# A change to a kernel

A Trainium2 kernel in raw Bass. Each change is traced through the code before it is run; then its result is given, and at the end why.

## The inputs

From the reference program:

~~~python
kernel_name = 'mk_adj_preln_d1_adj_r2_df2ebb'
_drawn_inputs = setup_inputs
def setup_inputs(seed: int=0):
    np.random.seed(seed)
    _w = jnp.asarray
    def _rec_inputs():
        import jax
        import jax.numpy as jnp
        _gk = jax.random.key(seed)
        x = -0.0001538 + 1 * jax.random.normal(jax.random.fold_in(_gk, 1), (32, 256, 384), jnp.float32)
        _a = jax.random.bernoulli(jax.random.fold_in(_gk, 2), 0.0625, (32, 256, 256))
        _a = jnp.logical_or(_a, jnp.eye(256, dtype=bool))
        adj = _a
        return (x, adj)
    x, adj = _rec_inputs()
    def _L0_gnn_setup():
        import jax, jax.numpy as jnp
        import numpy as np
        B, S, H = (4, 1024, 384)
        NUM_HEADS = 6
        HEAD_SIZE = H // NUM_HEADS
        NEG = -9000000000000000.0
        def _heads(x):
            b, s, _ = x.shape
            return x.reshape(b, s, NUM_HEADS, HEAD_SIZE).transpose(0, 2, 1, 3)
        key = jax.random.key(seed)
        ks = jax.random.split(key, 10)
        seq_inputs = jax.random.normal(ks[0], (B, S, H), dtype=jnp.float32)
        gm = jax.random.randint(ks[1], (B, S, S), 0, 2) > 0
        graph_mask = gm | jnp.eye(S, dtype=bool)[None]
        sc = 1.0 / np.sqrt(H)
        Wq = jax.random.normal(ks[2], (H, H), dtype=jnp.float32) * sc
        bq = jnp.zeros((H,), dtype=jnp.float32)
        Wk = jax.random.normal(ks[3], (H, H), dtype=jnp.float32) * sc
        bk = jnp.zeros((H,), dtype=jnp.float32)
        Wv = jax.random.normal(ks[4], (H, H), dtype=jnp.float32) * sc
        bv = jnp.zeros((H,), dtype=jnp.float32)
        Wf = jax.random.normal(ks[5], (H, H), dtype=jnp.float32) * sc
        bf = jnp.zeros((H,), dtype=jnp.float32)
        return {'seq_inputs': seq_inputs, 'Wq': Wq, 'bq': bq, 'Wk': Wk, 'bk': bk, 'Wv': Wv, 'bv': bv, 'Wf': Wf, 'bf': bf, 'graph_mask': graph_mask}
    _L0_gnn_all = _L0_gnn_setup()
    _L0_gnn_in = {k: v for k, v in _L0_gnn_all.items() if k in ('Wq', 'bq', 'Wk', 'bk', 'Wv', 'bv', 'Wf', 'bf')}
    del _L0_gnn_all
    return {'x': x, 'adj': adj, 'L0_gnn_Wq': _L0_gnn_in['Wq'], 'L0_gnn_bq': _L0_gnn_in['bq'], 'L0_gnn_Wk': _L0_gnn_in['Wk'], 'L0_gnn_bk': _L0_gnn_in['bk'], 'L0_gnn_Wv': _L0_gnn_in['Wv'], 'L0_gnn_bv': _L0_gnn_in['bv'], 'L0_gnn_Wf': _L0_gnn_in['Wf'], 'L0_gnn_bf': _L0_gnn_in['bf']}
def setup_inputs(seed=0):
    import zlib
    import numpy as np
    out = dict(_drawn_inputs(seed))
    spreads = {'L0_gnn_bq': (0.0, 0.8),
     'L0_gnn_bk': (0.0, 0.8),
     'L0_gnn_bv': (0.0, 0.1),
     'L0_gnn_bf': (0.0, 0.1)}
    factors = {}
    for name, (base, spread) in spreads.items():
        noise = np.random.default_rng([zlib.crc32(name.encode()), seed]).standard_normal(out[name].shape)
        drawn = base * np.exp(spread * noise) if base else spread * noise
        out[name] = jnp.asarray(drawn.astype(out[name].dtype))
    for name, factor in factors.items():
        out[name] = (out[name] * factor).astype(out[name].dtype)
    return out
~~~

## The kernel

This version passes the check below. Parts that the changes do not touch are left out, as marked.

~~~python
import math
from contextlib import ExitStack
import concourse.bass as bass
from concourse import mybir
F32 = mybir.dt.float32
F16 = mybir.dt.float16
I32 = mybir.dt.int32
ALU = mybir.AluOpType
ACT = mybir.ActivationFunctionType
AX_X = mybir.AxisListType.X
P = 128
HEADS = 6
# ... lines 13 to 21 left out
EXPONENT = 0x7F800000
WARM_UPS = 22
WARM_UPS_MORE = 14
FAR = 3.0e38
RING = 4
def gnn_attention(nc, x, adj, Wq, bq, Wk, bk, Wv, bv, Wf, bf, out):
    B, S, H = x.shape
    D = H // HEADS
    C = H // P
# ... lines 31 to 37 stand in the diff
    with ctx:
        def sb(name, shape, dt):
            return ctx.enter_context(nc.sbuf_tensor(name, shape, dt))
        def bank(name):
            return ctx.enter_context(nc.psum_tensor(name, [P, 512], F32))
        def sem(name):
            return ctx.enter_context(nc.semaphore(name))
        w_raw = sb("w_raw", [P, 4, C, H], F32)
        w_hi = sb("w_hi", [P, 4, C, H], F16)
        w_lo = sb("w_lo", [P, 4, C, H], F16)
# ... lines 48 to 51 left out
        bf_row = sb("bf_row", [1, H], F32)
        ones_row = sb("ones_row", [1, P], F32)
        bf_full = sb("bf_full", [P, H], F32)
# ... lines 55 to 72 left out
        x_in = [sb(f"x_in{p}", [P, QT, H], F32) for p in range(RING)]
        adj_in = [sb(f"adj_in{p}", [P, QT, S], adj.dtype) for p in range(2)]
        residual = [sb(f"residual{p}", [P, QT, H], F32) for p in range(RING)]
        mask = [sb(f"mask{p}", [P, QT, S], F32) for p in range(2)]
# ... lines 77 to 81 left out
        normed = sb("normed", [P, QT, H], F32)
        h_rows = sb("h_rows", [P, 2, C, QT, P], F16)
        h_cols = [sb(f"h_cols{p}", [P, 2, C, S], F16) for p in range(2)]
        qk32 = [sb(f"qk32_{j}", [P, 2, S], F32) for j in range(C)]
        split = [[sb(f"split{p}_{j}", [P, 4, S], F16) for j in range(C)] for p in range(2)]
        v_hi = [sb(f"v_hi{p}", [P, QT, HEADS, V1], F16) for p in range(2)]
        v_lo = [sb(f"v_lo{p}", [P, QT, HEADS, D], F16) for p in range(2)]
        logits = [sb(f"logits{u}", [P, 2, S], F32) for u in range(3)]
        least = [sb(f"least{u}", [P, 2], F32) for u in range(3)]
        raised = [sb(f"raised{u}", [P, 2], F32) for u in range(3)]
        probs = [sb(f"probs{u}", [P, 2, S], F32) for u in range(3)]
        p_rows = [sb(f"p_rows{u}", [P, 2, 2, S], F16) for u in range(UNITS)]
        p_cols = [sb(f"p_cols{u}", [P, 2, 2, QT, P], F16) for u in range(UNITS)]
        inv_sum = [sb(f"inv_sum{t}", [P, HEADS], F32) for t in range(QT)]
        context = [sb(f"context{t}", [P, HEADS, D], F32) for t in range(QT)]
# ... lines 97 to 110 stand in the diff
        adj_loaded = [sem(f"adj_loaded{p}") for p in range(2)]
        p_placed = [sem(f"p_placed{u}") for u in range(UNITS)]
        out_stored = [sem(f"out_stored{t}") for t in range(QT)]
        dve_chain = sem("dve_chain")
        pool_const = sem("pool_const")
        peak_ready = sem("peak_ready")
        peaks_spread = sem("peaks_spread")
        peaks_joined = sem("peaks_joined")
        pool_chain = sem("pool_chain")
# ... lines 120 to 136 left out
        h_hi_ready = sem("h_hi_ready")
        h_lo_ready = sem("h_lo_ready")
        h_placed = sem("h_placed")
        qk_ready = sem("qk_ready")
        qk32_ready = sem("qk32_ready")
        qk_hi_ready = sem("qk_hi_ready")
        qk_lo_ready = sem("qk_lo_ready")
        v_ready = sem("v_ready")
# ... lines 145 to 150 stand in the diff
        p_hi_ready = sem("p_hi_ready")
        p_lo_ready = sem("p_lo_ready")
        pt_ready = sem("pt_ready")
        pt_hi_ready = sem("pt_hi_ready")
        pt_lo_ready = sem("pt_lo_ready")
        ctx_ready = sem("ctx_ready")
        inv_ready = sem("inv_ready")
        context_ready = sem("context_ready")
        ct_ready = sem("ct_ready")
        ct_hi_ready = sem("ct_hi_ready")
        ct_lo_ready = sem("ct_lo_ready")
        out_ready = sem("out_ready")
        result_ready = sem("result_ready")
        class Batch:
            def __init__(self, k):
                self.k, self.parity, self.slot = k, k % 2, k % RING
            def __add__(self, n):
                return Batch(self.k + n)
            def exists(self):
                return 0 <= self.k < B
            def count(self, per, extra=0):
                return self.k * per + extra
            def dma_count(self, buffers):
                return (self.k // buffers + 1) * 16
        def wait(eng, s, value):
# ... lines 176 to 190 stand in the diff
        def cycles(cycle):
            for k in range(1, B - 1):
                cycle(Batch(k))
        x_v = x.rearrange("b (t p) h -> b p t h", p=P)
        adj_v = adj.rearrange("b (t p) k -> b p t k", p=P)
        out_v = out.rearrange("b (t p) h -> b t p h", p=P)
        block = ctx.enter_context(nc.Block())
        @block.sync
        def _(sp):
# ... lines 200 to 203 left out
            def store(b, t):
                wait(sp, result_ready, b.count(2, t + 1))
                sp.dma_start(out_v[b.k, t], result[t][:]).then_inc(out_stored[t], 16)
            def transpose_probs(b, u):
                wait(sp, p_lo_ready, b.count(UNITS, u + 1))
# ... lines 209 to 231 left out
            def cycle(b):
                here, before, front = b.exists(), (b + -1).exists(), (b + 1).exists()
                if before:
                    transpose_probs(b + -1, 4)
                if (b + -2).exists():
                    store(b + -2, 0)
                if before:
                    transpose_probs(b + -1, 5)
                if here:
                    transpose_probs(b, 0)
                if (b + -2).exists():
                    store(b + -2, 1)
                if here and (b + 4).exists():
                    wait(sp, residual_ready, b.count(2, 2))
                    load_x(b + 4)
                if here:
                    transpose_probs(b, 1)
                if (b + 2).exists():
                    transpose_h(b + 2)
                if here:
                    transpose_probs(b, 2)
                if (b + 3).exists() and front:
                    wait(sp, mask_ready, (b + 1).count(2, 2))
                    load_adj(b + 3)
                if here:
# ... lines 257 to 267 left out
            def store_last(t):
                sp.wait_ge(result_ready, LAST.count(2, t + 1))
                sp.dma_start(out_v[LAST.k, t], normed[:, t]).then_inc(out_stored[t], 16)
            transpose_probs(PREV, 4)
            store(PREV + -1, 0)
            transpose_probs(PREV, 5)
            transpose_probs(LAST, 0)
            store(PREV + -1, 1)
            for u in (1, 2, 3):
                transpose_probs(LAST, u)
            store(PREV, 0)
            store(PREV, 1)
            store_last(0)
            store_last(1)
            for t in range(QT):
                sp.wait_ge(out_stored[t], 16 * (B + 1))
        @block.gpsimd
        def _(pool):
# ... lines 286 to 293 left out
            def make_mask(b):
                wait(pool, adj_loaded[b.parity], b.dma_count(2))
                wait(pool, logits_ready, (b + -1).count(2 * UNITS, 0))
# ... lines 297 to 303 left out
            def add_bias(b):
                wait(pool, x_loaded[b.slot], b.dma_count(RING))
                if (b + -RING).exists():
                    wait(pool, result_ready, (b + -RING).count(2, 2))
                for t in range(QT):
                    pool.tensor_tensor(residual[b.slot][:, t], x_in[b.slot][:, t], bf_full[:],
                                       ALU.add).then_inc(residual_ready, 1)
            def probs_lo(b, u):
                wait(pool, p_hi_ready, b.count(UNITS, u + 1))
                pool.tensor_tensor(p_rows[u][:, 1], probs[u % 3][:], p_rows[u][:, 0],
                                   ALU.subtract).then_inc(p_lo_ready, 1)
# ... lines 315 to 349 left out
            add_bias(Batch(0))
            probs_lo(Batch(0), 0)
            make_mask(Batch(1))
            probs_lo(Batch(0), 1)
            normalise(Batch(2))
            split_lo(Batch(1), 0)
            probs_lo(Batch(0), 2)
            split_lo(Batch(1), 1)
            probs_lo(Batch(0), 3)
            add_bias(Batch(1))
            probs_lo(Batch(0), 4)
            split_lo(Batch(1), 2)
            def cycle(b):
                here, before, front = b.exists(), (b + -1).exists(), (b + 1).exists()
                if before:
                    probs_lo(b + -1, 5)
                if (b + 2).exists():
                    normalise(b + 2)
                if here:
                    probs_lo(b, 0)
                if front:
# ... lines 371 to 386 stand in the diff
                    split_lo(b + 1, 2)
            cycles(cycle)
            def raise_last(u):
                pool.wait_ge(logits_ready, LAST.count(2 * UNITS, 2 * u + 2))
                pool.tensor_scalar(raised[u % 3][:], least[u % 3][:], P_RAISE, None, ALU.add).then_inc(raised_ready, 1)
            probs_lo(PREV, 5)
            raise_last(0)
            raise_last(1)
            probs_lo(LAST, 0)
            raise_last(2)
            probs_lo(LAST, 1)
            raise_last(3)
            probs_lo(LAST, 2)
            raise_last(4)
            probs_lo(LAST, 3)
            raise_last(5)
        @block.scalar
        def _(act):
            def exps(b, u):
                wait(act, p_lo_ready, b.count(UNITS, u - 2))
                wait(act, logits_ready, b.count(2 * UNITS, 2 * u + 2))
                act.activation(raised[u % 3][:], least[u % 3][:], ACT.Identity,
                               bias=p_raise[:, 0:1]).then_inc(raised_ready, 1)
                wait(act, raised_ready, b.count(UNITS, u + 1))
                for a in range(2):
                    act.activation(probs[u % 3][:, a], logits[u % 3][:, a], ACT.Exp,
                                   bias=raised[u % 3][:, a:a + 1], scale=-1.0).then_inc(probs_ready, 1)
            def probs_hi(b, u):
                wait(act, probs_ready, b.count(2 * UNITS, 2 * u + 2))
                act.activation(p_rows[u][:, 0], probs[u % 3][:], ACT.Copy).then_inc(p_hi_ready, 1)
            def h_hi_part(b):
                for n, (c0, c1, src) in enumerate(((0, 2, R_HT[0]), (2, 3, R_HT[1]))):
                    wait(act, ht_ready, b.count(2, n + 1))
                    act.activation(h_cols[b.parity][:, 0, c0:c1].rearrange("p c s -> p (c s)"),
                                   src[:, 0:(c1 - c0) * S], ACT.Relu).then_inc(h_hi_ready, 1)
# ... lines 422 to 427 left out
            def qk_full(b, j):
                wait(act, qk_ready, b.count(C, j + 1))
                for n in range(2):
                    act.activation(qk32[j][:, n], R_QK[j][:, n * S:(n + 1) * S], ACT.Identity,
                                   bias=qk_bias_s[:, n, j:j + 1], scale=qkv_ratio[:, n:n + 1])\
                       .then_inc(qk32_ready, 1)
            def v_hi_part(b, t):
                wait(act, v_ready, b.count(2, t + 1))
                act.activation(v_hi[b.parity][:, t, :, 0:D], R_V[t][:, 0:H].rearrange("p (h d) -> p h d", d=D),
# ... lines 437 to 443 stand in the diff
                               scale=w_scale(n)).then_inc(w_hi_ready, 1)
            def load_column(dst, src):
                act.dma_start(dst, src.rearrange("(c p) -> p c", p=P),
                              allow_slow_non_contiguous=True).then_inc(small_in, 16)
            load_column(qk_bias[:, 0], bq)
            load_column(qk_bias[:, 1], bk)
            load_column(bv_col[:], bv)
            act.dma_start(bf_row[:], bf.rearrange("(a n) -> a n", a=1)).then_inc(small_in, 16)
# ... lines 452 to 471 left out
            act.activation(bf_full[:], ctx_bank[:, 0:H], ACT.Copy).then_inc(bf_ready, 1)
            h_hi_part(Batch(1))
            exps(Batch(0), 0)
            probs_hi(Batch(0), 0)
            v_hi_part(Batch(0), 0)
            exps(Batch(0), 1)
            v_hi_part(Batch(0), 1)
            probs_hi(Batch(0), 1)
            qk_full(Batch(1), 0)
            exps(Batch(0), 2)
            probs_hi(Batch(0), 2)
            qk_full(Batch(1), 1)
            exps(Batch(0), 3)
            probs_hi(Batch(0), 3)
            qk_full(Batch(1), 2)
            h_hi_rows(Batch(2))
            exps(Batch(0), 4)
            probs_hi(Batch(0), 4)
            exps(Batch(0), 5)
            probs_hi(Batch(0), 5)
            v_hi_part(Batch(1), 0)
            act.wait_ge(scales_ready, 3)
            weights_hi(3)
            def cycle(b):
                here, before, front = b.exists(), (b + -1).exists(), (b + 1).exists()
                if here:
                    exps(b, 0)
                    probs_hi(b, 0)
                if here:
# ... lines 501 to 515 stand in the diff
                    exps(b, 3)
                    probs_hi(b, 3)
                if front:
                    qk_full(b + 1, 2)
                if here:
                    exps(b, 4)
                    probs_hi(b, 4)
                if before:
                    context_hi(b + -1, 1)
                if here:
                    exps(b, 5)
                    probs_hi(b, 5)
                if front:
                    v_hi_part(b + 1, 0)
            cycles(cycle)
            def exps_last(u):
                act.wait_ge(raised_ready, LAST.count(UNITS, u + 1))
                act.wait_ge(p_lo_ready, LAST.count(UNITS, u - 2))
                for a in range(2):
                    act.activation(probs[u % 3][:, a], logits[u % 3][:, a], ACT.Exp,
                                   bias=raised[u % 3][:, a:a + 1], scale=-1.0).then_inc(probs_ready, 1)
            def turned_hi(u, nth):
                act.wait_ge(pt_ready, nth)
                act.activation(p_cols[u][:, 0].rearrange("p a s q -> p (a s q)"), last_pt[u][:],
                               ACT.Copy).then_inc(pt_hi_ready, 1)
# ... lines 541 to 547 stand in the diff
            exps_last(1)
            probs_hi(LAST, 1)
            exps_last(2)
            probs_hi(LAST, 2)
            context_hi(PREV, 0)
            exps_last(3)
            probs_hi(LAST, 3)
            exps_last(4)
            exps_last(5)
            turned_hi(4, 1)
            context_hi(PREV, 1)
            turned_hi(5, 2)
            context_hi(LAST, 0)
            context_hi_last(UP_TO, 2)
            context_hi_last(FROM, 3)
        @block.vector
        def _(dve):
            chain = [0]
            def step(*instructions):
                for i in instructions:
                    i.then_inc(dve_chain, 1)
                chain[0] += len(instructions)
# ... lines 570 to 582 stand in the diff
                for n, (c0, c1, src) in enumerate(((0, 2, R_HT[0]), (2, 3, R_HT[1]))):
                    wait(dve, h_hi_ready, b.count(2, n + 1))
                    dve.scalar_tensor_tensor(
                        out=h_cols[b.parity][:, 1, c0:c1].rearrange("p c s -> p (c s)"), in0=src[:, 0:(c1 - c0) * S],
                        scalar=0.0, in1=h_cols[b.parity][:, 0, c0:c1].rearrange("p c s -> p (c s)"),
                        op0=ALU.max, op1=ALU.subtract).then_inc(h_lo_ready, 1)
            def h_lo_rows(b):
                for t in range(QT):
                    wait(dve, h_hi_ready, b.count(2, t + 1))
# ... lines 592 to 594 left out
            def qk_hi_part(b, j):
                wait(dve, qk32_ready, b.count(2 * C, 2 * j + 2))
                dve.tensor_copy(split[b.parity][j][:, 1:3], qk32[j][:]).then_inc(qk_hi_ready, 1)
            def v_lo_part(b, t):
                wait(dve, v_hi_ready, b.count(2, t + 1))
                dve.scalar_tensor_tensor(
                    out=v_lo[b.parity][:, t], in0=R_V[t][:, 0:H].rearrange("p (h d) -> p h d", d=D),
                    scalar=qkv_ratio[:, 2:3], in1=v_hi[b.parity][:, t, :, 0:D],
                    op0=ALU.mult, op1=ALU.subtract).then_inc(v_lo_ready, 1)
            def divide(b, t):
                wait(dve, ctx_ready, b.count(UNITS, C * (t + 1)))
                ctx_ps = ctx_of(b, t)
                dve.reciprocal(inv_sum[t][:], ctx_ps[:, :, D]).then_inc(inv_ready, 1)
                dve.wait_ge(inv_ready, b.count(2, t + 1))
                dve.tensor_tensor(context[t][:], ctx_ps[:, :, 0:D],
                                  inv_sum[t][:].unsqueeze(2).to_broadcast([P, HEADS, D]),
# ... lines 611 to 617 stand in the diff
                wait(dve, out_ready, b.count(2, t + 1))
                wait(dve, residual_ready, b.count(2, t + 1))
                wait(dve, out_stored[t], b.count(16, 16))
                dve.scalar_tensor_tensor(out=result[t][:], in0=out_of(b, t)[:, 0:H], scalar=out_unscale[:, 0:1],
                                         in1=residual[b.slot][:, t], op0=ALU.mult,
                                         op1=ALU.add).then_inc(result_ready, 1)
            def layer_stats(b, parts):
                if 0 in parts:
                    wait(dve, x_loaded[b.slot], b.dma_count(RING))
                for t in parts:
                    dve.bn_stats(out=stats[:, t], in_=x_in[b.slot][:, t]).then_inc(moments, 1)
# ... lines 629 to 647 left out
            def join_peaks(spread, cols, nth):
                dve.wait_ge(peaks_spread, nth)
                n = cols.stop - cols.start
                dve.tensor_reduce(peak_all[:, cols], spread[:, 0:n * P].rearrange("p (n q) -> p n q", n=n), AX_X,
                                  ALU.max).then_inc(peaks_joined, 1)
                dve.wait_ge(peaks_joined, nth)
            def weights_lo(n, nth, cols=slice(0, H)):
# ... lines 655 to 663 left out
            layer_stats(Batch(0), (0, 1))
# ... lines 665 to 676 left out
            join_peaks(peak_bank, slice(0, 4), 1)
            step(dve.tensor_scalar(qkv_bound[:, 0:2], peak_all[:, 0:2], LEAST, None, ALU.max),
                 dve.scalar_tensor_tensor(out=qkv_bound[:, 2:4], in0=peak_all[:, 0:2], scalar=float(H),
                                          in1=peak_all[:, 2:4], op0=ALU.mult, op1=ALU.add))
            step(dve.tensor_scalar(qkv_bound[:, 2:4], qkv_bound[:, 2:4], LEAST_QK, None, ALU.max))
            powers(slice(0, 4), qkv_bound, qkv_scale, qkv_unscale, 1)
# ... lines 683 to 686 left out
            layer_stats(Batch(1), (0,))
            qk_hi_part(Batch(0), 0)
            dve.wait_ge(w_in[2], 16)
            weight_peak(2, peak[:, 4:5]).then_inc(peak_ready, 1)
            qk_hi_part(Batch(0), 1)
            layer_stats(Batch(1), (1,))
            join_peaks(peak_bank, slice(4, 5), 2)
            step(dve.tensor_scalar(qkv_bound[:, 4:5], peak_all[:, 4:5], LEAST, None, ALU.max),
                 dve.tensor_scalar(qkv_bound[:, 5:6], peak_all[:, 4:5], float(H), LEAST, ALU.mult, ALU.max))
            powers(slice(4, 6), qkv_bound, qkv_scale, qkv_unscale, 2)
            layer_moments(Batch(1))
            step(dve.scalar_tensor_tensor(out=qkv_ratio[:, 2:3], in0=qkv_scale[:, 5:6], scalar=1.0 / H_SCALE,
                                          in1=qkv_unscale[:, 4:5], op0=ALU.mult, op1=ALU.mult))
# ... lines 700 to 706 stand in the diff
            mask_and_max(Batch(0), 0)
            mask_and_max(Batch(0), 1)
            h_lo_part(Batch(1))
            dve.wait_ge(w_in[3], 16)
            weight_peak(3, peak[:, 5:6]).then_inc(peak_ready, 1)
            v_lo_part(Batch(0), 0)
            mask_and_max(Batch(0), 2)
            v_lo_part(Batch(0), 1)
            layer_stats(Batch(2), (0, 1))
            layer_moments(Batch(2))
            mask_and_max(Batch(0), 3)
            qk_hi_part(Batch(1), 0)
            scale_output()
            mask_and_max(Batch(0), 4)
            qk_hi_part(Batch(1), 1)
            layer_stats(Batch(3), (0,))
            qk_hi_part(Batch(1), 2)
            mask_and_max(Batch(0), 5)
            h_lo_rows(Batch(2))
            layer_stats(Batch(3), (1,))
            layer_moments(Batch(3))
            def cycle(b):
                here, before, front = b.exists(), (b + -1).exists(), (b + 1).exists()
                if here:
                    mask_and_max(b, 0)
                if before:
                    divide(b + -1, 0)
                if here:
                    mask_and_max(b, 1)
# ... lines 736 to 751 stand in the diff
                    mask_and_max(b, 3)
                if before:
# ... lines 754 to 768 stand in the diff
                    finish(b + -1, 0)
                    context_lo(b + -1, 1)
            cycles(cycle)
            def turned_lo(u, nth):
                dve.wait_ge(pt_hi_ready, nth)
                dve.tensor_tensor(p_cols[u][:, 1].rearrange("p a s q -> p (a s q)"), last_pt[u][:],
                                  p_cols[u][:, 0].rearrange("p a s q -> p (a s q)"),
                                  ALU.subtract).then_inc(pt_lo_ready, 1)
            def divide_last(chunks, units, nth):
                h = slice(2 * chunks.start, 2 * chunks.stop)
                ctx_ps = ctx_of(LAST, 1)
                dve.wait_ge(ctx_ready, LAST.count(UNITS, units))
                dve.reciprocal(inv_sum[1][:, h], ctx_ps[:, h, D]).then_inc(inv_ready, 1)
                dve.wait_ge(inv_ready, LAST.count(2, nth))
                dve.tensor_tensor(context[1][:, h], ctx_ps[:, h, 0:D],
                                  inv_sum[1][:, h].unsqueeze(2).to_broadcast([P, h.stop - h.start, D]),
                                  ALU.mult).then_inc(context_ready, 1)
# ... lines 786 to 792 stand in the diff
                dve.wait_ge(out_ready, LAST.count(2, t + 1))
                dve.wait_ge(residual_ready, LAST.count(2, t + 1))
                dve.scalar_tensor_tensor(out=normed[:, t], in0=out_of(LAST, t)[:, 0:H], scalar=out_unscale[:, 0:1],
# ... lines 796 to 807 stand in the diff
            mask_and_max(LAST, 5)
            divide(PREV, 1)
            finish(PREV, 0)
            turned_lo(4, 1)
            context_lo(PREV, 1)
            divide(LAST, 0)
            turned_lo(5, 2)
            finish(PREV, 1)
            divide_last(UP_TO, 5, 2)
            context_lo(LAST, 0)
# ... lines 818 to 823 left out
        def _(pe):
# ... lines 825 to 828 left out
            def transpose_h(b):
                for t in range(QT):
                    wait(pe, norm_ready, b.count(2, t + 1))
                for n, (c0, c1, dst) in enumerate(((0, 2, R_HT[0]), (2, 3, R_HT[1]))):
                    for c in range(c0, c1):
                        for t in range(QT):
                            o = (c - c0) * S + t * P
                            mm = pe.transpose(dst[:, o:o + P], normed[:, t, c * P:(c + 1) * P], ident[:])
                    mm.then_inc(ht_ready, 1)
            def project_qk(b, j, parts=(0, 1)):
                if j == 0 and b.k < BY_PE:
                    wait(pe, h_lo_ready, b.count(2, 2))
                elif j == 0:
                    wait(pe, h_placed, (b.k - BY_PE + 1) * 16)
                if j == 0 and (b + -3).exists():
                    wait(pe, ct_lo_ready, (b + -3).count(2, 2))
                if j == 1 and (b + -1).exists():
                    wait(pe, v_lo_ready, (b + -1).count(2, 1))
                if j == 2 and (b + -1).exists():
                    wait(pe, v_lo_ready, (b + -1).count(2, 2))
                for n in parts:
                    if not (b + -1).exists():
                        pe.wait_ge(w_lo_ready, 2 * j + n + 1)
                    for c in range(C):
                        col = pair(j)
                        mm = three(R_QK[j][:, n * S:(n + 1) * S], w_hi[:, n, c, col], w_lo[:, n, c, col],
                                   h_cols[b.parity][:, 0, c], h_cols[b.parity][:, 1, c], c == 0, c == C - 1)
                if 1 in parts:
                    mm.then_inc(qk_ready, 1)
            def project_v(b, t, chunks=range(C)):
                if not (b + -1).exists():
                    pe.wait_ge(w_lo_ready, 7)
                    pe.wait_ge(ones_ready, 2)
                if 0 in chunks:
                    wait(pe, qk32_ready, b.count(2 * C, 4 + 2 * t))
                for c in chunks:
                    tok = slice(t * P, (t + 1) * P)
                    mm = three(R_V[t][:, 0:H], h_cols[b.parity][:, 0, c, tok], h_cols[b.parity][:, 1, c, tok],
# ... lines 867 to 886 stand in the diff
                ctx_ps = ctx_of(b, t)
                if b.k == B - 1 and u >= 4:
                    pe.wait_ge(pt_lo_ready, u - 3)
                else:
                    wait(pe, p_placed[u], b.count(16, 16))
                if u == 0:
                    wait(pe, v_lo_ready, b.count(2, 2))
                if b.k == B - 1 and u == C:
                    pe.wait_ge(context_ready, b.count(2, 0))
                elif j == 0 and b.k != B - 1:
                    wait(pe, context_ready, b.count(2, t))
                for a in range(2):
                    h = 2 * j + a
                    for s in range(QT):
                        hi, lo = p_cols[u][:, 0, a, s], p_cols[u][:, 1, a, s]
                        vh, vl = v_hi[b.parity][:, s, h], v_lo[b.parity][:, s, h]
                        pe.matmul(ctx_ps[:, h], hi, vh, start=(s == 0), stop=False)
                        pe.matmul(ctx_ps[:, h, 0:D], hi, vl, start=False, stop=False)
                        mm = pe.matmul(ctx_ps[:, h], lo, vh, start=False, stop=(s == QT - 1))
# ... lines 906 to 923 stand in the diff
                mm.then_inc(out_ready, 1)
            pe.wait_ge(dve_chain, 1)
            for _ in range(WARM_UPS):
                pe.matmul(ring[2][:, 0:P], zeros[:], zeros[:], start=True, stop=True)
            def spread_peaks(bank, cols):
                for n in range(cols.start, cols.stop):
                    o = (n - cols.start) * P
                    mm = pe.transpose(bank[:, o:o + P], peak[:, n:n + 1].to_broadcast([P, P]), ident[:])
                mm.then_inc(peaks_spread, 1)
            pe.wait_ge(pool_const, 5)
            transpose_h(Batch(0))
            pe.wait_ge(peak_ready, 4)
            spread_peaks(peak_bank, slice(0, 4))
            for _ in range(WARM_UPS_MORE):
                pe.matmul(ring[2][:, 0:P], zeros[:], zeros[:], start=True, stop=True)
            for j in range(C):
                project_qk(Batch(0), j)
# ... lines 941 to 947 stand in the diff
            pe.wait_ge(w_in[3], 16)
            for c in range(C):
                mm = pe.matmul(ctx_bank[:, 0:H], bv_wide[:, c], w_raw[:, 3, c], start=False, stop=(c == C - 1))
            mm.then_inc(bias_ps_ready, 1)
# ... lines 952 to 965 stand in the diff
            apply_probs(Batch(0), 1)
            project_v(Batch(1), 1)
# ... lines 968 to 975 stand in the diff
                    elif here:
                        apply_probs(b, u - LAG)
                attend(0)
                if (b + -2).exists():
                    project_out(b + -2, 1)
                attend(1)
                if front:
                    project_qk(b + 1, 0)
                attend(2)
                if before:
                    transpose_context(b + -1, 0)
                if front:
                    project_qk(b + 1, 1)
                attend(3)
                if front:
# ... lines 991 to 994 left out
                if before:
                    project_out(b + -1, 0)
                if front:
                    project_v(b + 1, 0, (0,))
                attend(5)
                if before:
                    transpose_context(b + -1, 1)
                if front:
                    project_v(b + 1, 0, (1, 2))
                    project_v(b + 1, 1)
            cycles(cycle)
            def turn_probs(u):
# ... lines 1007 to 1013 stand in the diff
                        o = (a * QT + n) * P
                        mm = pe.transpose(last_pt[u][:, o:o + P], probs[u % 3][:, a, n * P:(n + 1) * P], ident[:])
                mm.then_inc(pt_ready, 1)
# ... lines 1017 to 1041 stand in the diff
            transpose_context(PREV, 1)
            turn_probs(4)
            apply_probs(LAST, 1)
            turn_probs(5)
            apply_probs(LAST, 2)
            project_out(PREV, 1)
            transpose_context(LAST, 0)
            apply_probs(LAST, 3)
            apply_probs(LAST, 4)
# ... lines 1051 to 1073 left out
~~~

## The check

Each version is built for the chip and then run in the instruction-level simulator with its race detector on. The run must end, and the outputs must be finite and agree with the reference within bounds. A version can fail by a data race, a semaphore race, a deadlock, NaN or inf, wrong values, a read of memory that it has not written, or a refusal by the build. The simulator fills memory that was never written with NaN and refuses most reads of bytes that still belong to an earlier tile.

## Change 1, to the kernel above

~~~diff
--- before.py
+++ after.py
@@ -31,7 +31,7 @@
     QT = S // P
     V1 = D + 1
     UNITS = QT * C
-    GROUPS = UNITS // 2
+    GROUPS = UNITS // C
     LAG = 4
     assert D * 2 == P and QT == 2 and C == 3 and B % 2 == 0
     ctx = ExitStack()
@@ -97,14 +97,13 @@
         ct_hi = [sb(f"ct_hi{t}", [P, C, P], F16) for t in range(QT)]
         ct_lo = [sb(f"ct_lo{t}", [P, C, P], F16) for t in range(QT)]
         result = [sb(f"result{t}", [P, H], F32) for t in range(QT)]
-        score_bank = [bank("scores0"), bank("scores1")]
-        peak_bank = bank("peaks")
+        score_bank = [bank(f"scores{n}") for n in range(3)]
+        peak_bank = score_bank[2]
         ctx_bank = bank("ctx")
         ring = [bank(f"ring{n}") for n in range(4)]
         R_HT = ring[0:2]
         R_QK = [ring[0], ring[3], ring[2]]
         R_V = [ring[3], ring[2]]
-        R_CT = [ring[1], ring[0]]
         w_in = [sem(f"w_in{n}") for n in range(4)]
         small_in = sem("small_in")
         x_loaded = [sem(f"x_loaded{p}") for p in range(RING)]
@@ -145,6 +144,7 @@
         v_hi_ready = sem("v_hi_ready")
         v_lo_ready = sem("v_lo_ready")
         scores_ready = sem("scores_ready")
+        shared_bank_done = sem("shared_bank_done")
         logits_ready = sem("logits_ready")
         probs_ready = sem("probs_ready")
         raised_ready = sem("raised_ready")
@@ -176,15 +176,24 @@
             if value > 0:
                 eng.wait_ge(s, value)
         LAST, PREV = Batch(B - 1), Batch(B - 2)
-        last_pt = {4: ring[2], 5: score_bank[0]}
+        last_pt = {4: ring[2], 5: score_bank[2]}
         UP_TO, FROM = slice(0, 2), slice(2, 3)
+        def score_of(u, a):
+            n, column = ((1, 0), (2, 0), (0, 0), (2, S), (0, S), (1, S))[u % C * 2 + a]
+            return score_bank[n][:, column:column + S]
         def out_of(b, t):
-            return ring[3] if t == 1 and b.k >= B - 2 else ring[1]
+            return ring[2] if t == 1 and b.k == B - 1 else ring[1]
+        def ct_of(b, t):
+            return (score_bank[0] if b.k == B - 1 else ring[1]) if t == 0 else ring[0]
         def ctx_of(b, t):
-            bank = peak_bank if b.k == B - 1 and t == 0 else ctx_bank
+            bank = ring[3] if b.k == B - 1 and t == 0 else ctx_bank
             return bank[:, 0:HEADS * V1].rearrange("p (h d) -> p h d", h=HEADS)
         def pair(j):
             return slice(j * P, (j + 1) * P)
+        def scored(b, u):
+            if b.k == 0:
+                return (1, 1, 2, 3, 3, 3)[u]
+            return 3 + (b.k - 1) * GROUPS + u // C + 1
         def w_scale(n):
             return f_scale[:, 0:1] if n == 3 else qkv_scale[:, W_COL[n]:W_COL[n] + 1]
         BY_PE = 2
@@ -371,16 +380,14 @@
                     make_mask(b + 1)
                 if here:
                     probs_lo(b, 1)
+                    probs_lo(b, 2)
                 if front:
                     split_lo(b + 1, 0)
-                if here:
-                    probs_lo(b, 2)
+                    add_bias(b + 1)
                 if front:
                     split_lo(b + 1, 1)
                 if here:
                     probs_lo(b, 3)
-                if front:
-                    add_bias(b + 1)
                 if here:
                     probs_lo(b, 4)
                 if front:
@@ -437,7 +444,7 @@
                                ACT.Copy, scale=qkv_ratio[:, 2:3]).then_inc(v_hi_ready, 1)
             def context_hi(b, t):
                 wait(act, ct_ready, b.count(2, t + 1))
-                act.activation(ct_hi[t][:].rearrange("p c q -> p (c q)"), R_CT[t][:, 0:H],
+                act.activation(ct_hi[t][:].rearrange("p c q -> p (c q)"), ct_of(b, t)[:, 0:H],
                                ACT.Copy).then_inc(ct_hi_ready, 1)
             def weights_hi(n, cols=slice(0, H)):
                 act.activation(w_hi[:, n, :, cols], w_raw[:, n, :, cols], ACT.Copy,
@@ -501,15 +508,15 @@
                     v_hi_part(b, 1)
                     exps(b, 1)
                     probs_hi(b, 1)
+                if here:
+                    exps(b, 2)
+                    probs_hi(b, 2)
+                if before:
+                    context_hi(b + -1, 0)
                 if front:
                     qk_full(b + 1, 0)
                 if (b + 2).exists():
                     h_hi_rows(b + 2)
-                if before:
-                    context_hi(b + -1, 0)
-                if here:
-                    exps(b, 2)
-                    probs_hi(b, 2)
                 if front:
                     qk_full(b + 1, 1)
                 if here:
@@ -541,7 +548,7 @@
             def context_hi_last(chunks, nth):
                 act.wait_ge(ct_ready, LAST.count(2, nth))
                 act.activation(ct_hi[1][:, chunks].rearrange("p c q -> p (c q)"),
-                               R_CT[1][:, chunks.start * P:chunks.stop * P], ACT.Copy).then_inc(ct_hi_ready, 1)
+                               ct_of(LAST, 1)[:, chunks.start * P:chunks.stop * P], ACT.Copy).then_inc(ct_hi_ready, 1)
             exps_last(0)
             probs_hi(LAST, 0)
             v_hi_part(LAST, 1)
@@ -570,13 +577,13 @@
                 dve.wait_ge(dve_chain, chain[0])
             def mask_and_max(b, u):
                 t, j = u // C, u % C
-                wait(dve, scores_ready, b.count(GROUPS, u // 2 + 1))
+                wait(dve, scores_ready, scored(b, u))
                 if u == 0:
                     wait(dve, mask_ready, b.count(2, 2))
                 wait(dve, probs_ready, b.count(2 * UNITS, 2 * u - 4))
                 for a in range(2):
                     dve.tensor_tensor_reduce(
-                        out=logits[u % 3][:, a], in0=score_bank[a][:, u % 2 * S:(u % 2 + 1) * S],
+                        out=logits[u % 3][:, a], in0=score_of(u, a),
                         in1=mask[b.parity][:, t], scale=logit_unscale[:, 0:1], scalar=FAR,
                         op0=ALU.add, op1=ALU.min, accum_out=least[u % 3][:, a:a + 1]).then_inc(logits_ready, 1)
             def h_lo_part(b):
@@ -611,7 +618,7 @@
                                   ALU.mult).then_inc(context_ready, 1)
             def context_lo(b, t):
                 wait(dve, ct_hi_ready, b.count(2, t + 1))
-                dve.tensor_tensor(ct_lo[t][:].rearrange("p c q -> p (c q)"), R_CT[t][:, 0:H],
+                dve.tensor_tensor(ct_lo[t][:].rearrange("p c q -> p (c q)"), ct_of(b, t)[:, 0:H],
                                   ct_hi[t][:].rearrange("p c q -> p (c q)"),
                                   ALU.subtract).then_inc(ct_lo_ready, 1)
             def finish(b, t):
@@ -700,7 +707,7 @@
             qk_hi_part(Batch(0), 2)
             weights_lo(2, 7)
             def scale_output():
-                join_peaks(peak_bank, slice(5, 6), 3)
+                join_peaks(ring[1], slice(5, 6), 3)
                 step(dve.tensor_scalar(f_bound[:], peak_all[:, 5:6], LEAST, None, ALU.max))
                 powers(slice(0, 1), f_bound, f_scale, f_unscale, 3)
                 step(dve.tensor_tensor(out_unscale[:], qkv_unscale[:, 5:6], f_unscale[:], ALU.mult))
@@ -736,16 +743,17 @@
                 if (b + -2).exists():
                     finish(b + -2, 1)
                 if here:
+                    mask_and_max(b, 2)
                     v_lo_part(b, 0)
                     v_lo_part(b, 1)
                 if b.k == 1:
                     weights_lo(3, 8)
-                if here:
-                    mask_and_max(b, 2)
+                if before:
+                    context_lo(b + -1, 0)
                 if front:
                     qk_hi_part(b + 1, 0)
-                if before:
-                    context_lo(b + -1, 0)
+                if (b + 3).exists():
+                    layer_stats(b + 3, (0,))
                 if (b + 2).exists():
                     h_lo_rows(b + 2)
                 if here:
@@ -754,15 +762,13 @@
                     divide(b + -1, 1)
                 if front:
                     qk_hi_part(b + 1, 1)
-                if (b + 3).exists():
-                    layer_stats(b + 3, (0,))
                 if here:
                     mask_and_max(b, 4)
-                if front:
-                    qk_hi_part(b + 1, 2)
                 if (b + 3).exists():
                     layer_stats(b + 3, (1,))
                     layer_moments(b + 3)
+                if front:
+                    qk_hi_part(b + 1, 2)
                 if here:
                     mask_and_max(b, 5)
                 if before:
@@ -786,7 +792,7 @@
             def context_lo_last(chunks, nth):
                 dve.wait_ge(ct_hi_ready, LAST.count(2, nth))
                 dve.tensor_tensor(ct_lo[1][:, chunks].rearrange("p c q -> p (c q)"),
-                                  R_CT[1][:, chunks.start * P:chunks.stop * P],
+                                  ct_of(LAST, 1)[:, chunks.start * P:chunks.stop * P],
                                   ct_hi[1][:, chunks].rearrange("p c q -> p (c q)"),
                                   ALU.subtract).then_inc(ct_lo_ready, 1)
             def finish_last(t):
@@ -796,12 +802,12 @@
                                          in1=residual[LAST.slot][:, t], op0=ALU.mult,
                                          op1=ALU.add).then_inc(result_ready, 1)
             mask_and_max(LAST, 0)
+            divide(PREV, 0)
             mask_and_max(LAST, 1)
-            divide(PREV, 0)
+            mask_and_max(LAST, 2)
             finish(PREV + -1, 1)
             v_lo_part(LAST, 0)
             v_lo_part(LAST, 1)
-            mask_and_max(LAST, 2)
             mask_and_max(LAST, 3)
             context_lo(PREV, 0)
             mask_and_max(LAST, 4)
@@ -867,20 +873,23 @@
                                w_hi[:, 2, c], w_lo[:, 2, c], c == 0, c == C - 1)
                 if C - 1 in chunks:
                     mm.then_inc(v_ready, 1)
-            def scores(b, g):
-                for u in (2 * g, 2 * g + 1):
+            def scores(b, units):
+                for u in units:
                     if u < C:
                         wait(pe, qk_hi_ready, b.count(C, u + 1))
                         wait(pe, qk_lo_ready, b.count(C, u + 1))
-                wait(pe, logits_ready, b.count(2 * UNITS, 4 * g))
-                for u in (2 * g, 2 * g + 1):
+                wait(pe, logits_ready, b.count(2 * UNITS, 2 * units[0]))
+                for u in units:
                     t, tile = u // C, split[b.parity][u % C]
                     for n, (q, k) in enumerate(((1, 2), (1, 3), (0, 2))):
                         for a in range(2):
+                            if u % C == 2 and n == 0 and a == 1:
+                                wait(pe, shared_bank_done, b.count(GROUPS, u // C + 1))
                             own = slice(D * a, D * a + D)
-                            mm = pe.matmul(score_bank[a][:, u % 2 * S:(u % 2 + 1) * S],
-                                           tile[own, q, t * P:(t + 1) * P], tile[own, k],
+                            mm = pe.matmul(score_of(u, a), tile[own, q, t * P:(t + 1) * P], tile[own, k],
                                            start=(n == 0), stop=(n == 2))
+                            if u % C == 0 and n == 2 and a == 0:
+                                mm.then_inc(shared_bank_done, 1)
                 mm.then_inc(scores_ready, 1)
             def apply_probs(b, u):
                 t, j = u // C, u % C
@@ -906,18 +915,22 @@
                 mm.then_inc(ctx_ready, 1)
             def transpose_context(b, t):
                 wait(pe, context_ready, b.count(2, t + 1))
-                if t == 0 and (b + -1).exists():
-                    wait(pe, result_ready, (b + -1).count(2, 2 if b.k < B - 1 else 1))
+                if t == 0 and b.k == B - 1:
+                    pe.wait_ge(logits_ready, b.count(2 * UNITS, 2 * UNITS))
+                elif t == 0 and (b + -1).exists():
+                    wait(pe, result_ready, (b + -1).count(2, 2))
                 if t == 1 and (b + 2).exists():
                     wait(pe, qk32_ready, (b + 2).count(2 * C, 2))
                 for c in range(C):
-                    mm = pe.transpose(R_CT[t][:, c * P:(c + 1) * P],
+                    mm = pe.transpose(ct_of(b, t)[:, c * P:(c + 1) * P],
                                       context[t][:, 2 * c:2 * c + 2].rearrange("p h d -> p (h d)"), ident[:])
                 mm.then_inc(ct_ready, 1)
             def project_out(b, t):
                 wait(pe, ct_lo_ready, b.count(2, t + 1))
-                if t == 1 and b.k < B - 2:
+                if t == 1:
                     wait(pe, result_ready, b.count(2, 1))
+                elif b.k == B - 1:
+                    pe.wait_ge(result_ready, PREV.count(2, 2))
                 for c in range(C):
                     mm = three(out_of(b, t)[:, 0:H], ct_hi[t][:, c], ct_lo[t][:, c],
                                w_hi[:, 3, c], w_lo[:, 3, c], c == 0, c == C - 1)
@@ -941,7 +954,8 @@
             pe.wait_ge(peak_ready, 5)
             pe.wait_ge(peaks_joined, 1)
             spread_peaks(peak_bank, slice(4, 5))
-            scores(Batch(0), 0)
+            pe.wait_ge(peaks_joined, 2)
+            scores(Batch(0), (0, 1))
             pe.wait_ge(small_in, 64)
             pe.matmul(ctx_bank[:, 0:H], ones_row[:], bf_row[:], start=True, stop=False)
             pe.wait_ge(wide_ready, C)
@@ -952,14 +966,13 @@
             transpose_h(Batch(1))
             project_v(Batch(0), 0)
             project_v(Batch(0), 1)
-            scores(Batch(0), 1)
+            scores(Batch(0), (2,))
             project_qk(Batch(1), 0)
             pe.wait_ge(peak_ready, 6)
-            pe.wait_ge(peaks_joined, 2)
-            spread_peaks(peak_bank, slice(5, 6))
+            spread_peaks(ring[1], slice(5, 6))
             project_qk(Batch(1), 1)
+            scores(Batch(0), (3, 4, 5))
             project_qk(Batch(1), 2)
-            scores(Batch(0), 2)
             pe.wait_ge(bf_ready, 1)
             apply_probs(Batch(0), 0)
             project_v(Batch(1), 0)
@@ -968,8 +981,8 @@
             def cycle(b):
                 here, before, front = b.exists(), (b + -1).exists(), (b + 1).exists()
                 def attend(u):
-                    if here and u % 2 == 0:
-                        scores(b, u // 2)
+                    if here and u % C == 0:
+                        scores(b, range(u, u + C))
                     if u < LAG:
                         if before:
                             apply_probs(b + -1, UNITS - LAG + u)
@@ -1007,7 +1020,7 @@
                 if u == 4:
                     pe.wait_ge(v_lo_ready, LAST.count(2, 2))
                 else:
-                    pe.wait_ge(logits_ready, LAST.count(2 * UNITS, 2 * UNITS))
+                    pe.wait_ge(logits_ready, LAST.count(2 * UNITS, 2 * UNITS - 2))
                 for a in range(2):
                     pe.wait_ge(probs_ready, LAST.count(2 * UNITS, 2 * u + a + 1))
                     for n in range(QT):
@@ -1017,25 +1030,23 @@
             def transpose_context_last(chunks, nth):
                 pe.wait_ge(context_ready, LAST.count(2, nth))
                 for c in range(chunks.start, chunks.stop):
-                    mm = pe.transpose(R_CT[1][:, c * P:(c + 1) * P],
+                    mm = pe.transpose(ct_of(LAST, 1)[:, c * P:(c + 1) * P],
                                       context[1][:, 2 * c:2 * c + 2].rearrange("p h d -> p (h d)"), ident[:])
                 mm.then_inc(ct_ready, 1)
             def project_out_last(chunks, nth):
                 pe.wait_ge(ct_lo_ready, LAST.count(2, nth))
-                pe.wait_ge(result_ready, PREV.count(2, 2))
                 for c in range(chunks.start, chunks.stop):
                     mm = three(out_of(LAST, 1)[:, 0:H], ct_hi[1][:, c], ct_lo[1][:, c],
                                w_hi[:, 3, c], w_lo[:, 3, c], c == 0, c == C - 1)
                 if chunks.stop == C:
                     mm.then_inc(out_ready, 1)
-            scores(LAST, 0)
+            scores(LAST, range(0, C))
             apply_probs(PREV, 2)
             project_out(PREV + -1, 1)
             apply_probs(PREV, 3)
-            scores(LAST, 1)
             transpose_context(PREV, 0)
             apply_probs(PREV, 4)
-            scores(LAST, 2)
+            scores(LAST, range(C, UNITS))
             apply_probs(PREV, 5)
             project_out(PREV, 0)
             apply_probs(LAST, 0)
~~~

### Trace

1. Hunks in order.
 - `GROUPS` 3→2.
 - Three score banks; `peak_bank` aliases `score_bank[2]`; `R_CT` dropped.
 - New semaphore `shared_bank_done`.
 - `last_pt[5]` becomes `score_bank[2]`; new `score_of`, `ct_of`, `scored`; `out_of` and `ctx_of` changed.
 - Pool order: `probs_lo(b,2)` and `add_bias(b+1)` come earlier.
 - ACT: `ct_of` operands; `exps(b,2)` and `context_hi(b-1,0)` come before `qk_full(b+1,0)`.
 - DVE: `scored` waits, `score_of` operands, third peak join from `ring[1]`, several reorders.
 - PE: `scores` by unit list, changed waits in `transpose_context`, `project_out`, `turn_probs`, `project_out_last`, and new prologue, cycle and tail order.

2. PSUM space and names. Before: 2+1+1+4 = 8 banks. After: 3+1+4 = 8 banks of 2 KiB. It fits. Every printed `R_CT` use is replaced.

3. Row tiles. Head a=0 contracts partitions 0–63 and a=1 contracts 64–127. The Trainium skill's PSUM page says different row tiles must not write one bank at once. The map gives u%3=0: banks 1,2; u%3=1: banks 0,2; u%3=2: banks 0,1. Bank 0 sees only a=0 and bank 2 only a=1. Bank 1 sees u=0 a=0, then u=2 a=1. Before that write stands `wait(pe, shared_bank_done, b.count(GROUPS, u // C + 1))`, met by u=0's n=2, a=0 matmul. Values: batch 0 increments to 1 (u=0) and 2 (u=3), and waits for 1 and 2; batch 5 increments to 11 and 12, and waits for 11 and 12; batch 31 for 63 and 64. The reverse direction, u=3 a=0 after u=2 a=1, needs `logits_ready` ≥ 12b+6, so DVE has read unit 2. The next batch waits for 12b.

4. Start flags. `start=(n==0)` clears a whole bank's bits. Do two open groups share a bank? Within a unit the heads use different banks, and each group has its n=2 matmul before the next unit starts. Data at the other column half is kept. No sum is broken.

5. Counts. `scored`: batch 0 has calls (0,1), (2,), (3,4,5), giving 1,1,2,3,3,3. Batch 1 gives 4 and 5; batch 31 gives 3+60+1=64 and 65. Total increments are 3+2·31=65. DVE never reads a bank that is being filled: (2,) waits for logits 4, (3,4,5) for 6.

6. Peaks in bank 2. Spread 1 is read under `peaks_joined` 1 and spread 2 under 2; the new `pe.wait_ge(peaks_joined, 2)` stands before the first scores. The third spread goes to `ring[1]`, whose last content is batch 1's R_HT. `project_qk(Batch(1),0)` waited for `h_lo_ready` 4 just before. The next writer is `transpose_context(Batch(0),0)`, with no result wait, but it waits for `context_ready`, raised by DVE after `scale_output` joined. `join_peaks` reads columns 0:128, exactly those written.

7. Prologue progress. `scores(0,(2,))` needs masks 0 and 1, which DVE issues first. `project_qk(1,1)` needs `v_lo_part(0,0)`, ahead of `mask_and_max(0,2)`. `scores(0,(3,4,5))` then needs logits 6. DVE's `mask_and_max(0,3)` precedes `scale_output` and needs that call; PE's third spread needs only `weight_peak(3)`, earlier still. `qk_hi_part(1,2)` needs `project_qk(1,2)`, now after the scores, and only logits 6 holds those. No cycle.

8. Middle trip, b=5. PE: scores(5,0–2), apply(4,2), out(3,1), apply(4,3), qk(6,0), apply(4,4), ct(4,0), qk(6,1), scores(5,3–5), apply(4,5). DVE: mask 0, divide(4,0), mask 1, finish(3,1), mask 2, v_lo, context_lo(4,0), qk_hi(6,0), stats, h_lo_rows(7), mask 3. `apply(4,3)` needs divide(4,0), which needs only apply(4,2) and mask 0. `ct(4,0)` needs finish(3,1), before it on DVE. `qk(6,1)` needs v_lo. ACT reaches `context_hi(4,0)` after unit 2, whose logits are issued already. Pool's `probs_lo(5,2)` before `split_lo(6,0)` matches ACT's order. Everything needed by mask 3 lies earlier.

9. Does the longer batching break reuse of `qk32` or `split`? `qk_full(6,j)` follows `project_qk(6,j)`, which follows scores(5,0–2), now waiting for all three `qk_hi_ready` and `qk_lo_ready` counts. `split` of parity 0 was last read by scores(4,3–5), earlier on PE; matmuls complete in order.

10. Does `layer_moments(b+3)` moved before `qk_hi_part(b+1,2)` lose an order against `normalise(b+2)`? The bodies are left out. `h_lo_rows(b+2)` still precedes it and waits for `h_hi_ready` of b+2. `layer_stats(b+3,(0,))` now runs before that, but the prologue likewise runs `layer_stats(Batch(3),(0,))` before `h_lo_rows(Batch(2))`. The printed lines show no reader of `stats` on another engine. `x_loaded` for b+3 was requested one cycle earlier. `add_bias(b+1)` needs result b-3, finished in cycle b-1.

11. `ring[1]` in the tail. `project_out(PREV,0)` waits for `ct_lo_ready`; `project_out(PREV,1)` for result (PREV,0); `project_out(LAST,0)` for PREV's two results. `finish(PREV,0)` precedes `context_lo(PREV,1)` on DVE, so PE can advance.

12. `ring[3]` as context of LAST t=0: `apply_probs(LAST,0)` waits for `v_lo_ready` 2, so V is read. No later output uses `ring[3]`. Unit 3 goes to `ctx_bank` behind `context_ready` of PREV.

13. `ring[2]` takes turned unit 4, then out(LAST,1). `turned_lo(4)` comes before the `ct_lo_ready` increments that `project_out_last` awaits. Its removed result wait guarded nothing in `ring[2]`.

14. `score_bank[2]` for turned unit 5: the last score user is unit 4 a=1, and 12·31+10 covers unit 4. `score_bank[0]` for ct(LAST,0): the wait for all 12 logits covers units 4 and 5. ACT reads it first, DVE after `ct_hi_ready`.

15. Tail progress: scores(LAST,3–5) comes after ct(PREV,0) and apply(PREV,4). ct(PREV,0) needs divide(PREV,0) and finish(PREV-1,1), both before DVE's `mask_and_max(LAST,3)`. Logits 6 come earlier too. `context_lo(PREV,0)` after mask 3 holds only `project_out(PREV,0)`, later on PE.

16. Weighing: no printed access is left unordered and no cycle appears. The riskiest new access is the shared bank 1 write by two row tiles, closed by the `shared_bank_done` wait; next is out(LAST,1) in `ring[2]`. The left-out moment and tail lines keep some doubt. The forecast is a pass.

Verdict before the run: it passes the check (chance of passing: 87 in 100).

### Result

The version passed the check. It also gave the right result on a Trainium2 chip.

## Why change 1 passed

A near version failed with a data race:

~~~text
PsumBankConflict: PSUM bank conflict (core 0): PE WRITE(scores1) and the earlier PE WRITE(scores1) both use PSUM bank 1, partitions 0-31, and nothing orders them: the earlier instruction is PE instruction #189 and engine PE is only synchronized with PE instructions through #147. PSUM collision: two Tensor Engine matmuls from different row tiles (stationary operands at SBUF partitions 0 and 64, tiling mode 64x128) write the same PSUM bank quadrant (partitions 0-127 and 0-127) without ordering. The PE array runs different row tiles of one tiling mode concurrently; on trn2 this is NRT error 1004 (PSUM_COLLISION) at 4 or more fp32 columns per matmul and silently wrong sums at 1-2 columns.
[cut]
~~~

From that version to this one:

~~~diff
--- before.py
+++ after.py
@@ -145,4 +145,5 @@
         v_lo_ready = sem("v_lo_ready")
         scores_ready = sem("scores_ready")
+        shared_bank_done = sem("shared_bank_done")
         logits_ready = sem("logits_ready")
         probs_ready = sem("probs_ready")
@@ -883,7 +884,11 @@
                     for n, (q, k) in enumerate(((1, 2), (1, 3), (0, 2))):
                         for a in range(2):
+                            if u % C == 2 and n == 0 and a == 1:
+                                wait(pe, shared_bank_done, b.count(GROUPS, u // C + 1))
                             own = slice(D * a, D * a + D)
                             mm = pe.matmul(score_of(u, a), tile[own, q, t * P:(t + 1) * P], tile[own, k],
                                            start=(n == 0), stop=(n == 2))
+                            if u % C == 0 and n == 2 and a == 0:
+                                mm.then_inc(shared_bank_done, 1)
                 mm.then_inc(scores_ready, 1)
             def apply_probs(b, u):
~~~

The riskiest place is PSUM bank 1. `score_of` gives it unit 0's head a=0, with operands at partitions 0–63, and unit 2's head a=1, with operands at partitions 64–127. Units 3 and 5 repeat this.

From unit 3 onwards a single `scores` call issues all three units. Its one `logits_ready` wait precedes them all, so it cannot order unit 5 behind unit 3. The line that does is `wait(pe, shared_bank_done, b.count(GROUPS, u // C + 1))`, met by the increment on the a=0, n=2 matmul of unit 0 or 3.

The near version lacked the semaphore, the wait and the increment. Its message reports two PE writes to `scores1`, stationary operands at partitions 0 and 64, with PE synchronized only through #147 when the earlier of the two writes is #189. The units are not named. The likely pair is units 3 and 5 of batch 0, because the separate call `scores(Batch(0), (2,))` already waits for `logits_ready` 4, which covers unit 0.

The deciding rule is that different row tiles must not write one PSUM bank at the same time. It comes from the PSUM page of the Trainium skill and from the message. The opposite direction, unit 3 after unit 2, is ordered by `logits_ready` at 12b+6, and the next batch by 12b. No chip run of the near version is shown.

The trace in hindsight. The forecast was right. Step 3 decided it: it built the bank map, found bank 1 as the only one used by both row tiles, and gave the wait values 1 and 2, 11 and 12, 63 and 64, which recount correctly. Step 5's total of 65 also holds, as does step 14's 12·31+10. Step 10 leaned on the left-out bodies of `normalise` and `layer_moments`, and said so; step 8 left the omitted PE lines of the cycle unexamined. The passing run settles these doubts about order and progress for the simulator, and the chip run gave the right result.

To carry over. When a change remaps score tiles so that matmuls with stationary operands at partitions 0 and 64 share a PSUM bank within one issue group, list each bank's writers by row tile and look for a semaphore wait between them, in both directions, since a wait ahead of the whole group does not separate them.
